# A change to a kernel

A Trainium2 kernel in Tile for eight cores. Each change is traced through the code before it is run; then its result is given, and at the end why.

## The inputs

From the reference program:

~~~python
kernel_name = 'mk_adj_preln_d2_adj_r2_1d5219'
_drawn_inputs = setup_float32
def setup_float32(seed: int=0):
    np.random.seed(seed)
    _w = jnp.asarray
    def _rec_inputs():
        import jax
        import jax.numpy as jnp
        _gk = jax.random.key(0)
        x = -0.0002928 + 1 * jax.random.normal(jax.random.fold_in(_gk, 1), (2048, 256), jnp.float32)
        _a = jax.random.bernoulli(jax.random.fold_in(_gk, 2), 0.0078125, (2048, 2048))
        _a = jnp.logical_or(_a, jnp.swapaxes(_a, -1, -2))
        _a = jnp.logical_or(_a, jnp.eye(2048, dtype=bool))
        _af = _a.astype(jnp.float32)
        _af = _af * jax.random.uniform(jax.random.fold_in(_gk, 3), (2048, 2048), jnp.float32, 0.05, 1000000000.0)
        adj = _af
        return (x, adj)
    x, adj = _rec_inputs()
    def _L0_gnn_setup():
        import jax, jax.numpy as jnp
        import numpy as np
        N_HEADS = 4
        N_HIDDEN = 256
        SLOPE = 0.01
        NEG = -1000000000.0
        key = jax.random.key(0)
        k1, k2, k3, k4 = jax.random.split(key, 4)
        N, F_IN = (4096, 256)
        h = jax.random.normal(k1, (N, F_IN), dtype=jnp.float32)
        W = jax.random.normal(k2, (F_IN, N_HIDDEN * N_HEADS), dtype=jnp.float32) * 0.05
        a = jax.random.normal(k3, (N_HEADS, 2 * N_HIDDEN, 1), dtype=jnp.float32) * 0.05
        adj_mat = jnp.where(jax.random.uniform(k4, (N, N)) < 0.01, 0.0, NEG).astype(jnp.float32)
        return {'h': h, 'adj_mat': adj_mat, 'W': W, 'a': a}
    _L0_gnn_all = _L0_gnn_setup()
    _L0_gnn_in = {k: v for k, v in _L0_gnn_all.items() if k in ('W', 'a')}
    del _L0_gnn_all
    def _L1_gnn_setup():
        import jax, jax.numpy as jnp
        import numpy as np
        N = 4096
        F_IN = 256
        F_OUT = 256
        DENSITY = 0.01
        key = jax.random.key(0)
        k_x, k_adj, k_w, k_b = jax.random.split(key, 4)
        input_features = jax.random.normal(k_x, (N, F_IN), dtype=jnp.float32)
        adj = (jax.random.uniform(k_adj, (N, N)) < DENSITY).astype(jnp.float32)
        idx = jnp.arange(N)
        adj = adj.at[idx, idx].set(1.0)
        W = jax.random.normal(k_w, (F_IN, F_OUT), dtype=jnp.float32) / np.sqrt(F_IN)
        b = jax.random.normal(k_b, (F_OUT,), dtype=jnp.float32) * 0.01
        return {'input_features': input_features, 'adj': adj, 'W': W, 'b': b}
    _L1_gnn_all = _L1_gnn_setup()
    _L1_gnn_in = {k: v for k, v in _L1_gnn_all.items() if k in ('W', 'b')}
    del _L1_gnn_all
    return {'x': x, 'adj': adj, 'L0_gnn_W': _L0_gnn_in['W'], 'L0_gnn_a': _L0_gnn_in['a'], 'L1_gnn_W': _L1_gnn_in['W'], 'L1_gnn_b': _L1_gnn_in['b']}
def setup_float32(seed=0):
    import zlib
    import numpy as np
    out = dict(_drawn_inputs(seed))
    spreads = {}
    factors = {'L1_gnn_b': 6.897}
    for name, (base, spread) in spreads.items():
        noise = np.random.default_rng([zlib.crc32(name.encode()), seed]).standard_normal(out[name].shape)
        drawn = base * np.exp(spread * noise) if base else spread * noise
        out[name] = jnp.asarray(drawn.astype(out[name].dtype))
    for name, factor in factors.items():
        out[name] = (out[name] * factor).astype(out[name].dtype)
    return out
def setup_inputs():
    return {k: jnp.asarray(v).astype(jnp.bfloat16) for k, v in setup_float32(0).items()}
~~~

## The kernel

This version passes the check below.

~~~python
import concourse.bass as bass
import concourse.tile as tile
from concourse import mybir
from concourse.libnrt import PhysicalAddress
from concourse.replica_groups import get_dma_mask_from_physical, logical_to_physical_core_id
BF = mybir.dt.bfloat16
F16 = mybir.dt.float16
F32 = mybir.dt.float32
I32 = mybir.dt.int32
ALU = mybir.AluOpType
ACT = mybir.ActivationFunctionType
AX = mybir.AxisListType
GROUPS = [list(range(8))]
N = 2048
F = 256
H = 4
NT = 16
FO = F + 1
VSQ_SAFE = (43.0 / 16.2) ** 2
KINDS = "ABABABABABABAACCCBBAACBCBAAABCCB"
ORDER = {
    "dve": (
        "u3 u0 u6 u7 p0 p6 u4 u1 u2 p4 u10 p2 u9 u8 p10 p8 u12 u5 p14 p12 u11 u18 p15 u13 u17 p13 u20 p16"
        " u22 p21 R p20 u31 p23 E u27 u28 u25 u24 Y p27 u26 u19 M0 p26 p25 M1 p29 p19 p30 M2 M3"
    ),
    "act": "S0 S1 c14 c15 c16 c21 c23 E c29 c30 Y",
    "pe": (
        "a0 a3 a6 a7 a4 a2 a1 a10 a8 a9 a14 a12 a5 a15 a11 a13 a16 a18 a21 a20"
        " a23 a17 T a22 a31 J0 a27 a28 J1"
    ),
}
EARLY = 3
LAST = (26, 24, 25, 29, 19, 30)
SENDS = (3, 4, 6, 7)
def input_shard_spec():
    core = ("core_a", "core_b", "hbm")
    return {"x": (core, None), "adj": (core, None)}
def rank_route(arm, src_rank, dst_rank):
    base = arm.logical - arm.logical % 8
    node = arm.node_id_4
    src = PhysicalAddress.from_phys(logical_to_physical_core_id(base + src_rank, node))
    dst = PhysicalAddress.from_phys(logical_to_physical_core_id(base + dst_rank, node))
    return dst.pnc, dst.rid, get_dma_mask_from_physical(src.phys, dst.phys)
def kernel(tc, ins, outs):
    nc = tc.nc
    x, adj, W, a = ins["x"], ins["adj"], ins["L0_gnn_W"], ins["L0_gnn_a"]
    W1, b1 = ins["L1_gnn_W"], ins["L1_gnn_b"]
    out = outs[0]
    with tc.sbuf_pool(name="sb", bufs=1) as sb, tc.psum_pool(name="ps", bufs=1) as ps, tc.sbuf_pool(
        name="wk", bufs=4
    ) as wk:
        def bank(tag, shape, dt=F32, nm="pw"):
            return ps.tile(shape, dt, tag=tag, name=nm)
        xt = sb.tile([128, 2, F], BF, name="xt")
        nc.sync.dma_start(out=xt[:], in_=x[:, :].rearrange("(p t) f -> p t f", t=2))
        Wt = sb.tile([128, 2, H * F], BF, name="Wt")
        for ft in range(2):
            nc.sync.dma_start(out=Wt[:, ft, :], in_=W[ft * 128 : (ft + 1) * 128, :])
        a16 = sb.tile([16, 128], BF, name="a16")
        nc.sync.dma_start(out=a16[:], in_=a[:, :, :].flatten().rearrange("(r p) -> r p", p=128))
        adjall = sb.tile([128, 2, N], BF, name="adjall")
        adjt = [[adjall[:, t, c * 1024 : (c + 1) * 1024] for c in range(2)] for t in range(2)]
        adjr = adj[:, :].rearrange("(p t) j -> p t j", t=2)
        for t, lo, hi in ((0, 0, 1024), (0, 1024, 2048), (1, 0, 1024), (1, 1024, 1536), (1, 1536, 2048)):
            nc.sync.dma_start(out=adjall[:, t, lo:hi], in_=adjr[:, t, lo:hi])
        W1t = sb.tile([128, 2, F], BF, name="W1t")
        nc.sync.dma_start(out=W1t[:], in_=W1[:, :].rearrange("(t p) f -> p t f", p=128))
        b1t = sb.tile([128, F], BF, name="b1t")
        nc.sync.dma_start(out=b1t[:], in_=b1[:].unsqueeze(0).to_broadcast([128, F]))
        core = nc.sync.partition_id()
        def j_tile(k):
            return 2 * (k % 8) + k // 8
        def adj_block(src, t, jt):
            r = jt // 2
            s = (r % 4) * 256 + jt % 2
            return src[t][r // 4][:, s : s + 255 : 2]
        nc.scalar.preload_act_table_set("natural_log_exp_and_others")
        identt = sb.tile([128, 128], BF, name="identt")
        nc.gpsimd.memset(identt[:], 0.0)
        nc.gpsimd.affine_select(
            out=identt[:], in_=identt[:], compare_op=ALU.not_equal, fill=1.0,
            base=0, pattern=[[-1, 128]], channel_multiplier=1,
        )
        ident = identt[:]
        ones = sb.tile([128, 256], BF, name="ones")
        nc.vector.memset(ones[:], 1.0)
        hone = ones[:, 0:1]
        epst = sb.tile([128, 1], F32, name="epst")
        nc.vector.memset(epst[:], 1e-5)
        mine = sb.tile([128, 2, FO], BF, name="mine")
        nc.vector.memset(mine[:, :, F:FO], float(H))
        every2 = [sb.tile([128, 8, F], BF, name=f"res{t}") for t in range(2)]
        for t in range(2):
            nc.gpsimd.memset(every2[t][:], 0.0)
        def warmup(n):
            w_ = bank("y0", [128, 256], nm="warm")
            for _ in range(n):
                nc.tensor.matmul(w_[:], lhsT=ones[:, 0:128], rhs=ones[:], start=True, stop=True)
        def ln_a(s, nm):
            st = wk.tile([128, 6], F32, tag="bnst", name="bnst")
            nc.vector.bn_stats(st[:], s)
            mv = sb.tile([128, 2], F32, name=nm + "mv")
            nc.vector.bn_aggr(mv[:], st[:])
            return mv
        def ln_b(mv, nm):
            lnv = wk.tile([128, 1], F32, tag="lnv", name="lnv")
            nc.scalar.activation(lnv[:], mv[:, 1:2], ACT.Ln, bias=epst[:])
            rstd = sb.tile([128, 1], F32, name=nm + "rstd")
            nc.scalar.activation(rstd[:], lnv[:], ACT.Exp, scale=-0.5)
            return rstd
        def ln_relu_dve(d, s, mv, rstd):
            z = wk.tile([128, F], BF, tag="lnz", name="lnz")
            nc.vector.tensor_scalar(z[:], s, mv[:, 0:1], rstd[:], op0=ALU.subtract, op1=ALU.mult)
            nc.vector.tensor_scalar(d, z[:], 0.0, None, op0=ALU.max)
        def ln_nmr(mv, rstd, nm):
            nmr = sb.tile([128, 1], F32, name=nm + "nmr")
            nc.vector.scalar_tensor_tensor(
                nmr[:], in0=mv[:, 0:1], scalar=-1.0, in1=rstd[:], op0=ALU.mult, op1=ALU.mult
            )
            return nmr
        def ln_relu_act(d, s, rstd, nmr):
            nc.scalar.activation(d, s, ACT.Relu, bias=nmr[:], scale=rstd[:])
        amx = {}
        def amax_half(t, c):
            m = wk.tile([128, 512], BF, tag=f"mx{c}", bufs=2, name="mx")
            nc.vector.tensor_tensor(m[:], adjt[t][c][:, 0:512], adjt[t][c][:, 512:1024], op=ALU.max)
            amx[t, c] = m
        def amax_more(t, lo):
            m = amx[t, 0]
            nc.vector.tensor_tensor(m[:], m[:], adjt[t][1][:, lo : lo + 512], op=ALU.max)
        diag = sb.tile([128, 2, 128], BF, name="diag")
        def amax_comb(t):
            m = amx[t, 0]
            nc.vector.tensor_tensor(m[:], m[:], amx[t, 1][:], op=ALU.max)
        def amax_fold(t, w_):
            m = amx[t, 0]
            nc.vector.tensor_tensor(m[:, 0:w_], m[:, 0:w_], m[:, w_ : 2 * w_], op=ALU.max)
        am = sb.tile([128, 2], F32, name="am")
        def amax_max(t, w_):
            nc.vector.tensor_reduce(
                am[:, t : t + 1], amx[t, 0][:, 0:w_], axis=AX.X, op=ALU.max, negate=True
            )
        def amax_diag(t):
            nc.vector.tensor_scalar(diag[:, t, :], ident, am[:, t : t + 1], 1.0, op0=ALU.mult, op1=ALU.mult)
        def true_max_attention(sl):
            ds = bass.ds
            one = lambda nm, shape, dt=BF: sb.tile(shape, dt, name="tm_" + nm)
            Vs = one("Vs", [128, H, 8])
            v32 = V32[:].rearrange("p t h s -> p h s t")
            vview = Vs[:].rearrange("p h (l s t) -> p h l s t", l=2, s=2)
            nc.vector.tensor_copy(vview[:, :, 0], v32)
            nc.vector.tensor_tensor(vview[:, :, 1], v32, vview[:, :, 0], op=ALU.subtract)
            zero = one("zero", [128, 128])
            nc.vector.memset(zero[:], 0.0)
            hTa = AT[:].rearrange("p (k q) i -> p k (q i)", k=2).rearrange("p k (q i) -> p k q i", i=128)
            hr = one("hr", [128, F])
            hTt = one("hTt", [128, 2, 128])
            at = one("at", [128, 16, 128])
            vh = one("vh", [128, 8])
            si = one("si", [128, 1], F32)
            hq = one("hq", [128, 2, 128])
            z = one("z", [128, 16, 128], F32)
            mx = one("mx", [128, 1], F32)
            zs = one("zs", [128, 1], F32)
            E = one("E", [128, 16, 128])
            Er = one("Er", [128, 128])
            ET = one("ET", [128, 128])
            o = one("o", [128, F])
            oT = one("oT", [128, 2, 128])
            wc = one("wc", [128, 2, F])
            xa = one("xa", [128, 2, F], F32)
            nc.vector.tensor_copy(xa[:], xt[:])
            hall = one("hall", [128, NT, F])
            for u in range(2):
                nc.vector.tensor_copy(hall[:, u * 8 : u * 8 + 8, :], every[0][u][:, :, 0:F])
            adjv = adjall[:].rearrange("i t (r p u) -> i t u r p", r=8, u=2)
            zf = z[:].rearrange("i q p -> i (q p)")
            def init(k):
                nc.tensor.matmul(sl[k], lhsT=zero[:], rhs=zero[:], start=True, stop=False)
            def close(k):
                nc.tensor.matmul(sl[k], lhsT=zero[:], rhs=zero[:], start=False, stop=True)
            def turn(k, src):
                nc.tensor.matmul(sl[k], lhsT=src, rhs=ident, start=True, stop=True)
            with tc.For_i(0, NT, 1) as q:
                nc.vector.tensor_copy(hr[:], hall[:, ds(q, 1), 0:F].rearrange("p o f -> p (o f)"))
                for ft in range(2):
                    turn(ft, hr[:, ft * 128 : (ft + 1) * 128])
                    nc.vector.tensor_copy(hTa[:, ft, ds(q, 1), :].rearrange("f o p -> f (o p)"), sl[ft])
            with tc.For_i(0, 2, 1) as t:
                nc.vector.tensor_copy(hTt[:], hT[:, :, ds(t * 128, 128)])
                nc.vector.tensor_copy(
                    at[:].rearrange("i (u r) p -> i u r p", u=2),
                    adjv[:, ds(t, 1)].rearrange("i o u r p -> i (o u) r p"),
                )
                with tc.For_i(0, H, 1) as h:
                    nc.vector.tensor_copy(vh[:], Vs[:, ds(h, 1), :].rearrange("p o f -> p (o f)"))
                    nc.vector.tensor_copy(wc[:], Wt[:, :, ds(h * F, F)])
                    for k in range(4):
                        c = k // 2 * 4 + k % 2
                        nc.tensor.matmul(
                            sl[0][:, 0:1], lhsT=hTt[:, k % 2, :], rhs=vh[:, c : c + 1], start=k == 0, stop=k == 3
                        )
                    nc.vector.tensor_copy(si[:], sl[0][:, 0:1])
                    with tc.For_i(0, NT, 1) as q:
                        nc.vector.tensor_copy(hq[:], hTa[:, :, ds(q, 1), :].rearrange("f k o p -> f k (o p)"))
                        for k in range(4):
                            c = k // 2 * 4 + 2 + k % 2
                            nc.tensor.matmul(
                                sl[0], lhsT=vh[:, c : c + 1].to_broadcast([128, 128]), rhs=hq[:, k % 2],
                                start=k == 0, stop=k == 3,
                            )
                        nc.vector.tensor_scalar(
                            z[:, ds(q, 1), :].rearrange("i o p -> i (o p)"), sl[0], si[:], None, op0=ALU.add
                        )
                    nc.vector.scalar_tensor_tensor(zf, in0=zf, scalar=0.01, in1=zf, op0=ALU.mult, op1=ALU.max)
                    nc.vector.tensor_tensor(z[:], z[:], at[:], op=ALU.add)
                    nc.vector.tensor_reduce(mx[:], zf, axis=AX.X, op=ALU.max, negate=True)
                    nc.scalar.activation(E[:].rearrange("i q p -> i (q p)"), zf, ACT.Exp, bias=mx[:], accum_out=zs[:])
                    nc.vector.tensor_scalar(zs[:], zs[:], float(H), None, op0=ALU.mult)
                    nc.vector.reciprocal(zs[:], zs[:])
                    init(1)
                    init(2)
                    with tc.For_i(0, NT, 1) as q:
                        nc.vector.tensor_copy(Er[:], E[:, ds(q, 1), :].rearrange("i o p -> i (o p)"))
                        nc.vector.tensor_copy(hr[:], hall[:, ds(q, 1), 0:F].rearrange("p o f -> p (o f)"))
                        turn(0, Er[:])
                        nc.vector.tensor_copy(ET[:], sl[0])
                        for k in range(2):
                            nc.tensor.matmul(
                                sl[1 + k], lhsT=ET[:], rhs=hr[:, k * 128 : (k + 1) * 128], start=False, stop=False
                            )
                    for k in range(2):
                        close(1 + k)
                        nc.vector.tensor_scalar(o[:, k * 128 : (k + 1) * 128], sl[1 + k], zs[:], None, op0=ALU.mult)
                    for k in range(2):
                        turn(3 * k, o[:, k * 128 : (k + 1) * 128])
                        nc.vector.tensor_copy(oT[:, k], sl[3 * k])
                    for c in range(2):
                        cs = slice(c * 128, (c + 1) * 128)
                        for k in range(2):
                            nc.tensor.matmul(sl[1 + c], lhsT=oT[:, k], rhs=wc[:, k, cs], start=k == 0, stop=k == 1)
                        acc_ = xa[:, ds(t, 1), cs].rearrange("i o f -> i (o f)")
                        nc.vector.tensor_tensor(acc_, acc_, sl[1 + c], op=ALU.add)
            nc.vector.tensor_copy(xt[:], xa[:])
            nc.vector.memset(Wt[:], 0.0)
        sched = tc.manual_schedule(
            engines={
                mybir.EngineType.PE, mybir.EngineType.Activation, mybir.EngineType.DVE, mybir.EngineType.Pool
            }
        )
        sched.__enter__()
        warmup(14)
        mv0 = ln_a(xt[:, 0, :], "l00")
        rs0 = ln_b(mv0, "l00")
        mv1 = ln_a(xt[:, 1, :], "l01")
        rs1 = ln_b(mv1, "l01")
        z0 = [wk.tile([128, F], BF, tag="lnz", name="lnz") for t in range(2)]
        for t, (mv, rs) in enumerate(((mv0, rs0), (mv1, rs1))):
            nc.vector.tensor_scalar(z0[t][:], xt[:, t, :], mv[:, 0:1], rs[:], op0=ALU.subtract, op1=ALU.mult)
        for t in range(2):
            nc.vector.tensor_scalar(mine[:, t, 0:F], z0[t][:], 0.0, None, op0=ALU.max)
        WT = [sb.tile([128, 8, 128], BF, name=f"WT{ft}") for ft in range(2)]
        hT = sb.tile([128, 2, F], BF, name="hT")
        pT = bank("x0", [128, 2, F], BF)
        def w_trans(ft, half, eng_copy, tag):
            p = bank(tag, [128, 4, 128], BF)
            for c in range(4):
                lo = (half * 4 + c) * 128
                nc.tensor.transpose(p[:, c, :], Wt[:, ft, lo : lo + 128], ident)
            eng_copy(WT[ft][:, half * 4 : half * 4 + 4, :], p[:])
        w_trans(0, 0, nc.scalar.copy, "x1")
        aT = sb.tile([128, 16], BF, name="aT")
        pa = bank("y1", [128, 16], BF)
        nc.tensor.transpose(pa[:], a16[:], ident[0:16, 0:16])
        nc.vector.tensor_copy(aT[:], pa[:])
        aTv = aT[:].rearrange("p (h s t) -> p h t s", h=H, s=2, t=2)
        w_trans(0, 1, nc.vector.tensor_copy, "x2")
        w_trans(1, 0, nc.scalar.copy, "x3")
        for t in range(2):
            for dt in range(2):
                nc.tensor.transpose(
                    pT[:, dt, t * 128 : (t + 1) * 128], mine[:, t, dt * 128 : (dt + 1) * 128], ident
                )
        amax_half(0, 0)
        w_trans(1, 1, nc.scalar.copy, "y2")
        nc.scalar.copy(hT[:], pT[:])
        GT = sb.tile([128, NT, 2, 128], BF, name="GT")
        AT = sb.tile([128, NT, F], BF, name="AT")
        pG = {}
        def g_trans(t, q, tag):
            p = bank(tag, [128, 4, 128], nm="pG")
            pG[t, q] = p
            for k in range(4):
                nc.tensor.matmul(
                    p[:, k, :], lhsT=adj_block(adjt, t, j_tile(q * 4 + k)), rhs=ident, start=k == 0, stop=False
                )
        def g_max(t, q):
            nc.tensor.matmul(
                pG[t, q][:], lhsT=ones[:, 0:128], rhs=diag[:, t : t + 1, :].to_broadcast([128, 4, 128]),
                start=False, stop=True,
            )
        def g_exp(t, q):
            nc.scalar.activation(GT[:, q * 4 : q * 4 + 4, t, :], pG[t, q][:], ACT.Exp)
        pv = bank("y3", [128, 2, 2 * H])
        pq = bank("y0", [128, 1])
        def vmm(ft, heads):
            for h in heads:
                for dt in range(2):
                    nc.tensor.matmul(
                        pv[:, ft, h * 2 : h * 2 + 2], lhsT=WT[ft][:, h * 2 + dt, :], rhs=aTv[:, h, dt, :],
                        start=dt == 0, stop=dt == 1,
                    )
        amax_half(0, 1)
        amax_comb(0)
        g_trans(0, 2, "y1")
        vmm(0, range(H))
        vmm(1, (0, 1))
        g_trans(0, 3, "x1")
        vmm(1, (2, 3))
        V = sb.tile([128, 2, H, 2], BF, name="V")
        nc.scalar.copy(V[:].rearrange("p t h s -> p t (h s)"), pv[:])
        ssq = sb.tile([128, 1], BF, name="ssq")
        vsq = wk.tile([128, 16], F32, tag="vsq", name="vsq")
        with nc.allow_low_precision(reason="compared with a bound that has slack"):
            nc.scalar.activation(vsq[:], pv[:].rearrange("p t c -> p (t c)"), ACT.Square, accum_out=ssq[:])
        V32 = sb.tile([128, 2, H, 2], F32, name="V32")
        nc.scalar.copy(V32[:].rearrange("p t h s -> p t (h s)"), pv[:])
        gate = sb.tile([128, 2], F32, name="gate")
        flag = sb.tile([1, 1], I32, name="flag")
        g_trans(0, 0, "x2")
        pd = bank("x0", [128, 2, H])
        for t in range(2):
            for ft in range(2):
                nc.tensor.matmul(
                    pd[:, t, :], lhsT=hT[:, ft, t * 128 : (t + 1) * 128], rhs=V[:, ft, :, 1],
                    start=ft == 0, stop=ft == 1,
                )
        nc.tensor.matmul(pq[:], lhsT=ones[:, 0:128], rhs=ssq[:], start=True, stop=True)
        amax_half(1, 0)
        amax_fold(0, 256)
        nc.vector.tensor_scalar(gate[:, 0:1], pq[:], VSQ_SAFE, None, op0=ALU.is_le)
        nc.vector.tensor_scalar(gate[:, 1:2], pq[:], VSQ_SAFE, -0.99, op0=ALU.is_le, op1=ALU.mult)
        nc.vector.tensor_scalar(flag[:], gate[0:1, 0:1], 0.5, None, op0=ALU.is_lt)
        unsafe = nc.values_load(
            flag[:],
            skip_runtime_bounds_check_because="a comparison wrote it",
        )
        amax_fold(0, 128)
        amax_more(1, 0)
        amax_max(0, 128)
        dmine = sb.tile([128, 2, H], F32, name="dmine")
        amax_more(1, 512)
        amax_diag(0)
        amax_max(1, 512)
        amax_diag(1)
        nc.scalar.copy(dmine[:], pd[:])
        vmine = sb.tile([128, 2, H], F32, name="vmine")
        nc.scalar.activation(vmine[:], pd[:], ACT.Exp, scale=gate[:, 0:1])
        dall = sb.tile([128, 8, 8], F32, name="dall")
        hv = [[sb.tile([128, FO], BF, name=f"hv{h}{t}") for t in range(2)] for h in range(H)]
        every = [[sb.tile([128, 8, FO], BF, name=f"ev{h}{t}") for t in range(2)] for h in range(H)]
        cch = tc.collective(
            replica_groups=GROUPS, shared_outs=[dall[:]] + [e[:] for eh in every for e in eh], sems=9, stream="gh"
        )
        cc = cch.__enter__()
        arrivals, waited = [], []
        def arrived():
            for sem, inc, dst in arrivals[len(waited) :]:
                waited.append(dst)
                cc.wait_inc(sem, inc, acquire=[dst])
        def share(dst, src):
            k = len(arrivals)
            inc = cc.remote_dma_broadcast_einops(dst, src, remote_sem=cc.sems[k], repeat="R p f -> S p R f")
            arrivals.append((cc.sems[k], inc, dst))
            if k == 0:
                arrived()
        def share_h(h, t):
            nc.gpsimd.tensor_scalar(
                hv[h][t][:], mine[:, t, :], vmine[:, t, h : h + 1], 1.0, op0=ALU.mult, op1=ALU.mult
            )
            share(every[h][t][:], hv[h][t][:])
        share(dall[:], dmine[:].rearrange("p t h -> p (t h)"))
        share_h(0, 0)
        share_h(1, 0)
        C = sb.tile([128, H, F], BF, name="C")
        S99 = sb.tile([128, H, F], F32, name="S99")
        pS = []
        for hp in range(2):
            p = bank(("y2", "y3")[hp], [128, 2, F])
            pS.append(p)
            for h2 in range(2):
                for ft in range(2):
                    h = hp * 2 + h2
                    nc.tensor.matmul(
                        p[:, h2, :], lhsT=V[:, ft, h, 0:1].to_broadcast([128, 128]), rhs=hT[:, ft, :],
                        start=ft == 0, stop=ft == 1,
                    )
        for t, q, tag in ((0, 1, "x3"), (1, 2, "x0"), (1, 3, "y0"), (1, 0, "y2")):
            g_trans(t, q, tag)
        for q in range(3):
            g_max(0, q)
        share_h(0, 1)
        share_h(1, 1)
        r = sb.tile([128, NT, H], F32, name="r")
        nd = sb.tile([128, NT, H], F32, name="nd")
        dv = dall[:].rearrange("p r (t h) -> p (r t) h", t=2)
        nc.scalar.activation(C[:, 0:2, :], pS[0][:], ACT.Exp, scale=gate[:, 1:2])
        nc.scalar.activation(r[:], dv, ACT.Exp, scale=gate[:, 1:2])
        nc.scalar.activation(C[:, 2:4, :], pS[1][:], ACT.Exp, scale=gate[:, 1:2])
        nc.gpsimd.tensor_scalar(nd[:], dv, gate[:, 1:2], 1.0, op0=ALU.mult, op1=ALU.mult)
        Us, Ps = {}, {}
        def u_dve(i):
            h0, jt = i // 16 * 2, j_tile(i % 16)
            U = wk.tile([128, 2, F], BF, tag="U", bufs=8, name="U")
            for h in range(2):
                nc.vector.tensor_scalar(
                    U[:, h, :], C[:, h0 + h, :], r[:, jt, h0 + h : h0 + h + 1], 1.0, op0=ALU.mult, op1=ALU.max
                )
            Us[i] = U
        def u_act(i):
            h0, jt = i // 16 * 2, j_tile(i % 16)
            U = wk.tile([128, 2, F], BF, tag="UA", bufs=3, name="UA")
            for h in range(2):
                nc.scalar.activation(
                    U[:, h, :], S99[:, h0 + h, :], ACT.Relu, bias=nd[:, jt, h0 + h : h0 + h + 1]
                )
            nc.scalar.activation(U[:], U[:], ACT.Exp)
            Us[i] = U
        def product(i, eng):
            P = wk.tile([128, 2, F], BF, tag="P", bufs=32, name="P")
            g = GT[:, i % 16 : i % 16 + 1].rearrange("p k t i -> p k (t i)")
            eng.tensor_tensor(P[:], Us[i][:], g.to_broadcast([128, 2, F]), op=ALU.mult)
            Ps[i] = P
        pending = [(2, 0), (3, 0), (2, 1), (3, 1)]
        O = {}
        uses = [i for tok in ORDER["pe"].split() for i in [int(tok[1:] or -1)] if tok[0] == "a"] + list(LAST)
        def attend(i, h2, t):
            h, k = i // 16 * 2 + h2, i % 16
            nc.tensor.matmul(
                O[h, t][:, 0:FO], lhsT=Ps[i][:, h2, t * 128 : (t + 1) * 128], rhs=every[h][k // 8][:, k % 8, :],
                start=i in (uses[0], uses[16]), stop=i in (uses[15], uses[31]),
            )
        A = [[sb.tile([128, N // 2], BF, name=f"A{t}{c}") for c in range(2)] for t in range(2)]
        acc = sb.tile([128, 2, N // 2], BF, name="acc")
        def row_acc(t):
            nc.gpsimd.tensor_tensor(acc[:, t], A[t][0][:], A[t][1][:], op=ALU.add)
        x1 = sb.tile([128, 2, F], F32, name="x1")
        h1 = [sb.tile([128, F], BF, name=f"h1{t}") for t in range(2)]
        every1 = [sb.tile([128, 8, F], BF, name=f"ev1{t}") for t in range(2)]
        rz = sb.tile([128, 2, H], F32, name="rz")
        Y = [sb.tile([128, H, F], BF, name=f"Y{t}") for t in range(2)]
        YT = [sb.tile([128, H, 2, 128], BF, name=f"YT{t}") for t in range(2)]
        px = {}
        def recip(t, h):
            nc.vector.reciprocal(rz[:, t, h : h + 1], O[h, t][:, F:FO])
        def evac(t, h):
            if h % 2 == 0:
                nc.vector.tensor_scalar(Y[t][:, h, :], O[h, t][:, 0:F], rz[:, t, h : h + 1], None, op0=ALU.mult)
            else:
                nc.scalar.activation(Y[t][:, h, :], O[h, t][:, 0:F], ACT.Copy, scale=rz[:, t, h : h + 1])
        pY = {}
        def transp(t, h, tag):
            p = pY[t, h] = bank(tag, [128, 2, 128], BF)
            for ft in range(2):
                nc.tensor.transpose(p[:, ft, :], Y[t][:, h, ft * 128 : (ft + 1) * 128], ident)
        def ycopy(t, h, act):
            (nc.scalar.copy if act else nc.vector.tensor_copy)(YT[t][:, h], pY[t, h][:])
        def transp2(t):
            p = pY[t, 0] = bank(("x2", "x3")[t], [128, 2, 2, 128], BF)
            for h in range(2):
                for ft in range(2):
                    nc.tensor.transpose(p[:, h, ft, :], Y[t][:, h, ft * 128 : (ft + 1) * 128], ident)
        def ycopy2(t, act):
            (nc.scalar.copy if act else nc.vector.tensor_copy)(YT[t][:, 0:2], pY[t, 0][:])
        def resid(t):
            px[t] = bank(("y2", "y3")[t], [128, F], nm="px")
            nc.tensor.matmul(px[t][:], lhsT=ident, rhs=xt[:, t, :], start=True, stop=False)
        def proj(t, hs, last=None):
            for h in hs:
                for ft in range(2):
                    nc.tensor.matmul(
                        px[t][:], lhsT=YT[t][:, h, ft, :], rhs=Wt[:, ft, h * F : (h + 1) * F],
                        start=False, stop=h == last and ft == 1,
                    )
        mvs = {}
        def layer_norm(t, between=lambda: None):
            st = wk.tile([128, 6], F32, tag="bnst", name="bnst")
            nc.vector.bn_stats(st[:], px[t][:])
            between()
            mv = sb.tile([128, 2], F32, name=f"l1{t}mv")
            nc.vector.bn_aggr(mv[:], st[:])
            mvs[t] = mv
        zps = [sb.tile([128, F], BF, name=f"zp{t}") for t in range(2)]
        def layer_sub(t):
            nc.vector.tensor_scalar(zps[t][:], px[t][:], mvs[t][:, 0:1], 0.0, op0=ALU.subtract, op1=ALU.max)
        def layer_rstd(t):
            return ln_b(mvs[t], f"l1{t}")
        def layer_out(cc, t, rs):
            if t:
                nc.vector.tensor_scalar(h1[t][:], zps[t][:], rs[:], None, op0=ALU.mult)
            else:
                nc.scalar.activation(h1[t][:], zps[t][:], ACT.Copy, scale=rs[:])
            return cc.remote_dma_broadcast_einops(
                every1[t][:], h1[t][:], remote_sem=cc.sems[t], repeat="R p f -> S p R f"
            )
        pc = []
        def colcnt(half):
            for jp in range(half * 4, half * 4 + 4):
                for k in range(2):
                    for t in range(2):
                        nc.tensor.matmul(
                            pc[0][:, jp, k, t : t + 1], lhsT=adj_block(A, t, jp * 2 + k), rhs=hone,
                            start=True, stop=True,
                        )
        pA = {}
        def a_trans(jp, tag):
            p = pA[jp] = bank(tag, [128, 2, 2, 128], BF)
            for k in range(2):
                for t in range(2):
                    nc.tensor.transpose(p[:, k, t, :], adj_block(A, t, jp * 2 + k), ident)
        def a_copy(jp, act):
            p = pA[jp]
            dst = AT[:, jp * 2 : jp * 2 + 2, :]
            if act:
                nc.scalar.copy(dst, p[:].rearrange("p k t i -> p k (t i)"))
            else:
                nc.vector.tensor_copy(dst, p[:].rearrange("p k t i -> p k (t i)"))
        g_trans(1, 1, "y3")
        for t, q in ((1, 0), (1, 1), (1, 2), (0, 3), (1, 3)):
            g_max(t, q)
        for t, q in ((0, 0), (0, 1), (1, 0), (1, 1)):
            g_exp(t, q)
        def attends(i):
            for h2 in range(2):
                for t in range(2):
                    attend(i, h2, t)
        def begin(ph):
            arrived()
            if ph:
                cch.__exit__(None, None, None)
            for k, tag in enumerate((("x2", "x3", "y2", "y3"), ("y1", "x1", "x0", "y0"))[ph]):
                O[k // 2 + 2 * ph, k % 2] = bank(tag, [128, 512], nm="O")
        done, counts = set(), {"c": 0, "q": 0, "b": 0}
        def ready(eng, tok):
            kind, i = tok[0], int(tok[1:] or -1)
            if kind == "p":
                return ("u" if KINDS[i] == "A" else "c") + tok[1:] in done
            if kind == "c":
                return counts["c"] - counts["q"] < 3
            if kind == "b":
                return "u" + tok[1:] in done
            if kind == "a":
                return ("b" if KINDS[i] == "B" else "p") + tok[1:] in done and (i < 16 or not pending)
            if kind == "R":
                return all(f"a{k}" in done for k in range(16))
            if kind == "E":
                return "R" in done
            if kind == "Y":
                return "T" in done
            if kind == "J":
                return ("Ydve", "Yact")[i] in done
            if kind == "r":
                return f"M{2 * i}" in done and f"M{2 * i + 1}" in done
            return True
        def emit(eng, tok):
            kind, i = tok[0], int(tok[1:] or -1)
            if kind == "u":
                u_dve(i)
            elif kind == "c":
                u_act(i)
                counts["c"] += 1
            elif kind == "p":
                product(i, nc.vector)
                counts["q"] += KINDS[i] == "C"
            elif kind == "b":
                product(i, nc.gpsimd)
                counts["b"] += 1
                if counts["b"] in SENDS:
                    share_h(*pending.pop(0))
            elif kind == "M":
                t, c = i // 2, i % 2
                nc.vector.tensor_scalar(A[t][c][:], adjt[t][c], 0.0, None, op0=ALU.not_equal)
            elif kind == "S":
                hs = slice(2 * i, 2 * i + 2)
                nc.scalar.activation(S99[:, hs], C[:, hs], ACT.Ln)
            elif kind == "a":
                if i in (uses[0], uses[16]):
                    begin(i // 16)
                attends(i)
            elif kind == "R":
                for h in (1, 0):
                    for t in range(2):
                        recip(t, h)
            elif kind == "E":
                for t in range(2):
                    evac(t, int(eng == "act"))
            elif kind == "T":
                for t in range(2):
                    transp2(t)
            elif kind == "Y":
                ycopy2(int(eng == "act"), eng == "act")
            elif kind == "J":
                resid(i)
                proj(i, range(2))
            elif kind == "r":
                row_acc(i)
            done.add(tok + eng if kind in "EY" else tok)
        queues = {eng: order.split() for eng, order in ORDER.items()}
        queues["pool"] = []
        for tok in queues["dve"]:
            if tok[0] == "u" and KINDS[int(tok[1:])] == "B":
                queues["pool"].append("b" + tok[1:])
        queues["pool"] += ["r0", "r1"]
        for _ in range(EARLY):
            emit("dve", queues["dve"].pop(0))
        arrived()
        slots = [bank(tag, [128, 128], nm="slot") for tag in ("x2", "x3", "y2", "y3")]
        with tc.If(unsafe > 0):
            true_max_attention([slot[:] for slot in slots])
        for t, q in ((0, 2), (1, 2), (0, 3), (1, 3)):
            g_exp(t, q)
        while any(queues.values()):
            moved = False
            for eng in ("pe", "pool", "act", "dve"):
                q = queues[eng]
                if q and ready(eng, q[0]):
                    emit(eng, q.pop(0))
                    moved = True
            assert moved, queues
        cnts = sb.tile([128, 8, 2], F32, name="cnts")
        cntr = sb.tile([128, 8, 2], F32, name="cntr")
        rows = sb.tile([128, 2], F32, name="rows")
        Zb = {(t, half): sb.tile([128, 2, 128], BF, name=f"Zb{t}{half}") for t in range(2) for half in range(2)}
        for z_ in Zb.values():
            nc.gpsimd.memset(z_[:], 0.0)
        with tc.collective(
            replica_groups=GROUPS, shared_outs=[every1[0][:], every1[1][:], cntr[:]], sems=3, stream="g1"
        ) as cc:
            def last(t, heads, lo, hi):
                for h in heads:
                    for i in LAST[lo:hi]:
                        attend(i, h - 2, t)
            last(0, (3, 2), 0, 4)
            last(0, (3, 2), 4, 6)
            recip(0, 3)
            evac(0, 3)
            recip(0, 2)
            evac(0, 2)
            last(1, (3,), 0, 6)
            last(1, (2,), 0, 1)
            transp(0, 3, "x2")
            ycopy(0, 3, False)
            last(1, (2,), 1, 2)
            transp(0, 2, "x3")
            ycopy(0, 2, False)
            recip(1, 3)
            evac(1, 3)
            last(1, (2,), 2, 4)
            proj(0, (3, 2), 2)
            last(1, (2,), 4, 6)
            transp(1, 3, "x0")
            ycopy(1, 3, True)
            pc.append(bank("x2", [128, 8, 2, 2], nm="pc"))
            colcnt(0)
            layer_norm(0, lambda: recip(1, 2))
            evac(1, 2)
            layer_sub(0)
            rs = layer_rstd(0)
            a_trans(0, "x3")
            transp(1, 2, "y1")
            ycopy(1, 2, False)
            proj(1, (3,))
            inc0 = layer_out(cc, 0, rs)
            a_copy(0, True)
            proj(1, (2,), 2)
            a_trans(1, "y0")
            a_copy(1, True)
            colcnt(1)
            layer_norm(1)
            nc.vector.tensor_reduce(cnts[:], pc[0][:], axis=AX.X, op=ALU.add)
            layer_sub(1)
            incc = cc.remote_dma_broadcast_einops(
                cntr[:], cnts[:], remote_sem=cc.sems[2], rearrange="R p S f -> S p R f"
            )
            for jp, tag in ((2, "x1"), (3, "y1"), (4, "x0"), (5, "x2"), (6, "x3"), (7, "y0")):
                a_trans(jp, tag)
            rs = layer_rstd(1)
            inc1 = layer_out(cc, 1, rs)
            for jp in range(2, 8):
                a_copy(jp, jp % 2 == 0)
            for t in range(2):
                nc.scalar.copy(x1[:, t, :], px[t][:])
            for t, inc in ((0, inc0), (1, inc1)):
                cc.wait_inc(cc.sems[t], inc, acquire=[every1[t][:]])
            cc.wait_inc(cc.sems[2], incc, acquire=[cntr[:]])
        deg = sb.tile([128, 2], F32, name="deg")
        rdeg = sb.tile([128, 2], F32, name="rdeg")
        for w_ in (512, 256, 128):
            if w_ == 256:
                nc.vector.tensor_reduce(deg[:], cntr[:].rearrange("p r t -> p t r"), axis=AX.X, op=ALU.add)
            if w_ == 128:
                nc.vector.reciprocal(rdeg[:], deg[:])
            nc.vector.tensor_tensor(acc[:, :, 0:w_], acc[:, :, 0:w_], acc[:, :, w_ : 2 * w_], op=ALU.add)
        nc.vector.tensor_reduce(rows[:], acc[:, :, 0:128], axis=AX.X, op=ALU.add)
        chunks = [(t, half) for t in range(2) for half in range(2)]
        c0, c1, d0, d1 = chunks
        Z = {}
        def z_bank(c, ft, tag):
            Z[c, ft] = bank(tag, [128, 64], nm="Z")
        def z_part(tj, c, ft, rs=range(8)):
            lo = c[0] * 128 + c[1] * 64
            for r in rs:
                nc.tensor.matmul(
                    Z[c, ft][:], lhsT=every1[tj][:, r, ft * 128 : (ft + 1) * 128],
                    rhs=AT[:, 2 * r + tj, lo : lo + 64],
                    start=tj == 0 and r == 0, stop=tj == 1 and r == 7,
                )
        for (c, ft), tag in zip(
            [(c, ft) for c in chunks for ft in range(2)], ("x1", "y1", "x0", "x2", "x3", "y0", "y2")
        ):
            z_bank(c, ft, tag)
        for rs in (range(6), range(6, 8)):
            for c, ft in Z:
                z_part(0, c, ft, rs)
        ratio = sb.tile([128, 2], F32, name="ratio")
        nc.vector.tensor_tensor(ratio[:], rows[:], rdeg[:], op=ALU.mult)
        def x1b(t):
            nc.vector.scalar_tensor_tensor(
                x1[:, t, :], in0=b1t[:], scalar=ratio[:, t : t + 1], in1=x1[:, t, :], op0=ALU.mult, op1=ALU.add
            )
        x1b(0)
        with tc.collective(replica_groups=GROUPS, shared_outs=[e[:] for e in every2], sems=4, stream="g2") as cc:
            def z_copy(c, ft):
                t, half = c
                nc.scalar.copy(Zb[c][:, ft, half * 64 : half * 64 + 64], Z[c, ft][:])
            def z_out(c, tag):
                t, half = c
                rows_ = slice(half * 64, half * 64 + 64)
                pz = bank(tag, [128, F], nm="pz")
                for ft in range(2):
                    nc.tensor.matmul(pz[:], lhsT=Zb[c][:, ft, :], rhs=W1t[:, ft, :], start=ft == 0, stop=ft == 1)
                nc.vector.scalar_tensor_tensor(
                    every2[t][rows_, 0, :], in0=pz[rows_, :], scalar=rdeg[rows_, t : t + 1], in1=x1[rows_, t, :],
                    op0=ALU.mult, op1=ALU.add,
                )
            def z_last(c, fts=(0, 1)):
                for ft in fts:
                    z_part(1, c, ft)
                    z_copy(c, ft)
            z_last(c0)
            z_last(c1)
            z_out(c0, "y3")
            x1b(1)
            z_last(d0)
            z_out(c1, "x1")
            z_bank(d1, 1, "y1")
            z_part(0, d1, 1)
            z_last(d1, (0,))
            z_out(d0, "x0")
            z_last(d1, (1,))
            z_out(d1, "x2")
            for arm in tc.SwitchCoreId([mybir.EngineType.Pool], n=128):
                rank = arm.logical % 8
                if rank:
                    pid, rid, mask = rank_route(arm, rank, 0)
                    for k, (t, half) in enumerate(chunks):
                        rows_ = slice(half * 64, half * 64 + 64)
                        cc.remote_dma(
                            every2[t][rows_, rank, :], every2[t][rows_, 0, :], remote_sem=cc.sems[k],
                            pid=pid, routing_id=rid, dma_engine_mask=mask,
                        )
                else:
                    cc.wait_entry_barrier(synchronizes=[])
                    total = sum(bin(rank_route(arm, r, 0)[2]).count("1") for r in range(1, 8))
                    for k, (t, half) in enumerate(chunks):
                        cc.wait_inc(cc.sems[k], total, acquire=[every2[t][half * 64 : half * 64 + 64]])
        sched.__exit__(None, None, None)
        outr = out[:, :].rearrange("(r p t) f -> p r t f", r=8, t=2)
        with tc.If(core == 0):
            for t, half in chunks:
                rows_ = slice(half * 64, half * 64 + 64)
                nc.sync.dma_start(out=outr[rows_, :, t, :], in_=every2[t][rows_])
~~~

## The check

Each version is built for the chip and then run in the instruction-level simulator with its race detector on. The run must end, and the outputs must be finite and agree with the reference within bounds. A version can fail by a data race, a semaphore race, a deadlock, NaN or inf, wrong values, a read of memory that it has not written, or a refusal by the build. The simulator fills memory that was never written with NaN and refuses most reads of bytes that still belong to an earlier tile. Tile gives a tile its slot at its first write; tiles of one tag take their slots in the order in which the code first writes them, while other ready work may be reordered; a deadlock over slots is found when the kernel is built. The race detector takes semaphore waits and drains, with what follows from them, as order. Queue order serves between TensorE's matmuls and transposes, except in the row-tile case below; on another engine it does not order a compute instruction's write after an earlier compute instruction's read, whatever the distance. It also counts as data races, when nothing orders them, two engines on one PSUM bank and 32-partition quadrant, reads included; two matmuls from different row tiles of one tiling mode into one bank and quadrant; and two Pool instructions in which different Q7 cores both read or both write the same 16 partitions, the cores being counted from each operand's start partition. A wait on an engine's compute instruction covers its earlier compute instructions. Most reads of SBUF or PSUM bytes last written under another tensor's name are refused, padding included.

## Change 1, to the kernel above

~~~diff
--- before.py
+++ after.py
@@ -17,20 +17,20 @@
 NT = 16
 FO = F + 1
 VSQ_SAFE = (43.0 / 16.2) ** 2
-KINDS = "ABABABABABABAACCCBBAACBCBAAABCCB"
+KINDS = "ABABABABABABAACCCBBAACACBCAABCCB"
 ORDER = {
     "dve": (
-        "u3 u0 u6 u7 p0 p6 u4 u1 u2 p4 u10 p2 u9 u8 p10 p8 u12 u5 p14 p12 u11 u18 p15 u13 u17 p13 u20 p16"
-        " u22 p21 R p20 u31 p23 E u27 u28 u25 u24 Y p27 u26 u19 M0 p26 p25 M1 p29 p19 p30 M2 M3"
+        "u3 u6 u0 u7 p0 p6 u2 u4 u1 u10 p2 u9 p4 u8 p10 u5 p8 u12 p14 u11 p12 u18 p15 u20 u13 u17 p13 p16"
+        " u22 p20 p21 p22 R u31 u27 p23 p27 u24 E M0 u28 p25 u26 u19 Y M1 p19 p29 p26 p30 M3 M2"
     ),
-    "act": "S0 S1 c14 c15 c16 c21 c23 E c29 c30 Y",
+    "act": "S1 S0 c14 c15 c16 c21 c23 c25 E c29 Y c30",
     "pe": (
-        "a0 a3 a6 a7 a4 a2 a1 a10 a8 a9 a14 a12 a5 a15 a11 a13 a16 a18 a21 a20"
-        " a23 a17 T a22 a31 J0 a27 a28 J1"
+        "a0 a3 a6 a7 a2 a1 a4 a10 a8 a9 a14 a12 a5 a15 a11 a13 a16 a18 a20 a21"
+        " a22 a17 a23 a27 T a24 a25 J1 J0"
     ),
 }
 EARLY = 3
-LAST = (26, 24, 25, 29, 19, 30)
+LAST = (31, 28, 19, 29, 26, 30)
 SENDS = (3, 4, 6, 7)
 def input_shard_spec():
     core = ("core_a", "core_b", "hbm")
@@ -341,10 +341,6 @@
         nc.vector.tensor_scalar(gate[:, 0:1], pq[:], VSQ_SAFE, None, op0=ALU.is_le)
         nc.vector.tensor_scalar(gate[:, 1:2], pq[:], VSQ_SAFE, -0.99, op0=ALU.is_le, op1=ALU.mult)
         nc.vector.tensor_scalar(flag[:], gate[0:1, 0:1], 0.5, None, op0=ALU.is_lt)
-        unsafe = nc.values_load(
-            flag[:],
-            skip_runtime_bounds_check_because="a comparison wrote it",
-        )
         amax_fold(0, 128)
         amax_more(1, 0)
         amax_max(0, 128)
@@ -614,6 +610,10 @@
         for _ in range(EARLY):
             emit("dve", queues["dve"].pop(0))
         arrived()
+        unsafe = nc.values_load(
+            flag[:],
+            skip_runtime_bounds_check_because="a comparison wrote it",
+        )
         slots = [bank(tag, [128, 128], nm="slot") for tag in ("x2", "x3", "y2", "y3")]
         with tc.If(unsafe > 0):
             true_max_attention([slot[:] for slot in slots])
~~~

### Trace

1. Hunks in diff order.
 - `KINDS`: 22 goes B to A, 24 stays B, 25 goes A to C. This touches the pools `U` (8 slots), `UA` (3), `P` (32) and the Pool queue.
 - `ORDER["dve"]`, `["act"]`, `["pe"]`: reordered. This moves the reads and writes of `O` (banks x2, x3, y2, y3, then y1, x1, x0, y0), `Y`, `pY` (x2, x3) and `px` (y2, y3).
 - `LAST`: now (31, 28, 19, 29, 26, 30), which touches `start`/`stop` of the accumulation groups.
 - `values_load(flag)`: moved from the gate code to just before the `If`. It touches `flag`.

2. `KINDS` against the queues. By index, A is 0 2 4 6 8 10 12 13 19 20 22 26 27; B is 1 3 5 7 9 11 17 18 24 28 31; C is 14 15 16 21 23 25 29 30. The dve list has a `u` for each of the 24 A and B indices and a `p` for each of the 21 A and C indices. The act list has the eight `c`. Nothing is missing or doubled.

3. PE coverage. The first sixteen `a` tokens are 0 3 6 7 2 1 4 10 8 9 14 12 5 15 11 13, all of 0..15. Then come 16 18 20 21 22 17 23 27 24 25, and `LAST` adds 31 28 19 29 26 30. So `uses` has 32 distinct entries, `uses[16]` is 16 and `uses[31]` is 30. `last(t, heads, lo, hi)` ends each head on 30, so `stop` falls on the final matmul.

4. Does the Pool queue still send four shares? Its order is b3 b7 b1 b9 b5 b11 b18 b17 b31 b24 b28. `SENDS = (3, 4, 6, 7)` falls on b1, b9, b11, b18. All four `pending` entries leave by b18, before a16, which needs `not pending`. Closed.

5. Slots of `U` with `bufs=8`. The `u` order is 3 6 0 7 2 4 1 10 9 8 5 12 11 18 20 13 17 22 31 27 24 28 26 19. Of the tiles eight earlier, these have their last use on dve, before the new `u`: u8 after p6, u5 after p0, u11 after p2, u18 after p4, u13 after p10, u22 after p8, u27 after p12, u26 after p20, u19 after p13. Each such `p` stands earlier in the dve list. For the others the tile eight earlier goes to a Pool product (b3 for u9, b7 for u12, b1 for u20, b9 for u17, b5 for u31, b11 for u24, b18 for u28) whose `u` is earlier, so even a wait for it would end. Closed.

6. Slots of `UA` with 3 buffers. `counts["c"] - counts["q"] < 3` holds c21 until p14, c23 until p15 and c25 until p16. `S1 S0` both precede c14, so the halves of `S99` are written before use. Closed.

7. `values_load` after the move. `flag` is an `sb` tile of its own, written by the `is_lt` before `vmine` is formed, and read later than before. `unsafe` is now defined immediately before `tc.If(unsafe > 0)`, its only use. No new wait on a later instruction appears.

8. The emission loop. Each round tries `("pe", "pool", "act", "dve")` in that order, one token each. `ready` tests nothing for `T`: it falls through to `return True`. Yet `transp2` reads `Y[t][:, h, ...]` for h = 0 and 1, which `E` writes: dve writes h = 0, act writes h = 1. Does every `E` still come out before `T`?

9. First rounds. `EARLY` takes u3 u6 u0. Round 1: Pool b3, act S1, dve u7. Round 2: b7, S0, p0. Round 3: pe a0 (`begin(0)`), c14, p6. dve is never blocked, so it emits its remaining token n in round n: p14 in 16, p15 in 20, p13 in 24, p16 in 25, p22 in 29, R in 30.

10. Middle rounds. pe: a14 in 17, a12 in 19, a5 in 20, a15 in 21, a11 in 22, a13 in 25, a16 in 26 (`begin(1)`), a18 in 27, a20 in 28, a21 in 29, a22 in 30, a17 in 31. R is legal in 30, as a0..a15 are done. act: c21 in 17, c23 in 21, c25 in 26, E in 31.

11. The deciding rounds. dve: u31 in 31, u27 in 32, p23 in 33, p27 in 34, u24 in 35, E in 36. pe: a23 in 34, since p23 came out in 33 after pe's turn; a27 in 35; T in 36. In round 36 pe has its turn before dve, so `T` is traced before dve's `E`. The result is relative: p27 at n gives a27 at n+1 and T at n+2, while u24 takes n+1 and E takes n+2. A count shifted by a round does not alter it.

12. Cross-check with the earlier order. There dve has `p23 E` and pe has `a23 a17 T`. With p23 at n, E follows at n+1, a23 at n+1, a17 at n+2 and T no sooner than n+3, so `E` preceded `T`. The missing test in `ready` did no harm there; the new order exposes it.

13. What `T` then meets. `transp2(0)` makes a tile of tag `x2` and writes it first with the transpose of `Y[0][:, 0, 0:128]`. Tag `x2` has one buffer, and its preceding tile is `O[0, 0]`, from `begin(0)`: k = 0 is x2 for `O[0, 0]`, k = 1 is x3 for `O[0, 1]`.

14. Is `O[0, 0]` finished by then? `recip(0, 0)` in R has read its column F. `evac(0, 0)` in dve's `E`, `nc.vector.tensor_scalar(Y[t][:, h, :], O[h, t][:, 0:F], ...)`, still has to read columns 0:F. A tile's release depends on all of its accessors, so slot x2 is freed only after that evac.

15. Does the evac wait for `T`? It writes `Y[0][:, 0, :]`, which the transposes traced earlier read. That is a write after a read, so it must follow them. The transposes need slot x2, the slot needs the evac, and the evac needs the transposes: a cycle. `x3` with `O[0, 1]` and `Y[1]` has the same one. Inside `manual_schedule` nothing listed can move the evac ahead of its own dependency.

16. Is another failure met first? `Y[0][:, 0, :]` has no earlier writer, since act's `E` wrote only h = 1. If `T` ever ran, it would read never-written bytes. But `T` cannot start without its bank, and the slot deadlock is found when the kernel is built. Only a builder check on reads of unwritten tile parts could come sooner; the printed lines show none, and act's `E` has already given `Y` its slot.

17. Remaining places. c29 passes with q at least 4. `Y` on act needs `T`, J1 needs `Yact`, and J0 needs `Ydve`; all of these become ready, so `assert moved` does not fire. The M tokens each occur once, so r0 and r1 follow.

18. Ranking: the cycle of `T`, bank x2 and dve's `E` is certain on every schedule and is met at the build. The never-written read of `Y` head 0 lies behind it. The `KINDS`, `LAST` and `values_load` edits hold by themselves. The forecast is a deadlock over the PSUM slot, with an uninitialised read as the less likely form.

Verdict before the run: it deadlocks (chance of passing: 3 in 100).

### Result

The version deadlocked.

~~~text
concourse.bass_interp.DeadlockException: Deadlock detected!
Tile pw_810 (needed by I-811, InstMatmult from kernel.py::468) is waiting for a slot of tag 'x2' of pool 'ps' (bufs=1); all of that tag's slots are held by O_565.
If the tiles on a line above must be live at the same time, raise bufs= for their tag or give some of them another tag.
Core 0, ins I-812, InstMatmult from kernel.py::468 deadlocked waiting for instruction I-811, InstMatmult from kernel.py::468 to start in instruction I-812
Core 0, ins I-813, InstMatmult from kernel.py::468 deadlocked waiting for instruction I-812, InstMatmult from kernel.py::468 to start in instruction I-813
Core 0, ins I-818, InstMatmult from kernel.py::468 deadlocked waiting for instruction I-816, InstMatmult from kernels/tile_own_4
~~~

## Trying a fix

Steps 11 to 15 found it: pw_810 is the tile that transp2(0) takes of tag x2, its first write is I-811, and the holder O_565 is O[0, 0], still owed dve's evac. The repair must keep T behind both E tokens; a test in ready does so for any order.

~~~diff
--- before.py
+++ after.py
@@ -554,4 +554,6 @@
             if kind == "Y":
                 return "T" in done
+            if kind == "T":
+                return "Edve" in done and "Eact" in done
             if kind == "J":
                 return ("Ydve", "Yact")[i] in done
~~~

T now comes out in round 37, after dve's E in round 36 and act's E in round 31, so the evacs precede the transposes and free x2 and x3. Neither E needs T, hence the loop still moves: a24 follows in 38, a25 in 40, J1 next, and J0 after dve's Y in 42. No slot is added. The remaining risk is a fault behind the first, most likely around the moved values_load; it weighs little. Chance of passing: 86 in 100.

The patched version passed the check.

The pass confirms that keeping `T` behind both `E` tokens is enough in the simulator; the patched version was not run on a chip. The patch cures the fault and gives up no overlap, since `T` reads what both `E` write and pe's token order is unchanged. The moved `values_load` and the new orders passed only together. `c` likewise has no test for `S0` and `S1`; only the act string's order protects it.

## Why change 1 failed

The rule that decides the case is the one-buffer release, from `bufs=1` in the code: a later tile of the tag gets the bank only after the last use of the earlier tile. A last use that is traced later and writes what the new tile's first writer reads cannot come first, so neither can run.

Nothing in `ready` protected these lines before the change. The order strings did: `p23 E` against `a23 a17 T` put dve's `E` at least a round ahead of `T`.

On a chip. The build stops while the instructions are being ordered, so no program exists and nothing reaches a chip.

The trace in hindsight. Steps 8 and 11 to 15 decided it, and they hold. The round numbers recount as written.

Step 16 weighed a build check on unwritten bytes as an earlier stop; the result settles that the slot deadlock came first. The never-written read of `Y` head 0 that it placed behind the deadlock was not run, and the patched version lacks it, since both `E` tokens now precede `T`. Its pass agrees with step 18 on the `KINDS`, `LAST` and `values_load` edits, taken together.

To carry over. When token orders for several engines are reshuffled, run the emission loop by hand for each token whose `ready` test does not name all of its producers. Check that its producers are emitted before it and that no remaining use of the single-buffer tile it replaces has to wait for it.
